# Rebalancing of the depthwise-convolution taps, their tail, and the interleave of step-two matmuls in the feed-forward phase

A Trainium2 kernel in raw Bass for eight cores, reviewed for correctness before it was run.

## The reference

~~~python
import numpy as np
import jax
import jax.numpy as jnp
def _softmax(x, axis=-1):
    return jax.nn.softmax(x, axis=axis)
def _gelu(x):
    return jax.nn.gelu(x, approximate=True)
def _silu(x):
    return jax.nn.silu(x)
def _sigmoid(x):
    return jax.nn.sigmoid(x)
def _layernorm(x, axis=-1, eps=1e-5):
    m = jnp.mean(x, axis=axis, keepdims=True)
    v = jnp.var(x, axis=axis, keepdims=True)
    return (x - m) / jnp.sqrt(v + eps)
def _scatter_add(tgt, idx, src, axis=0):
    return tgt.at[idx].add(src)
def _segment_sum(src, seg, n):
    return jax.ops.segment_sum(src, seg, n)
kernel_name = 'mk_seq_postln_d1_jaxref_1024_6e1247'
def setup_inputs(seed: int = 0):
    np.random.seed(seed)
    _w = jnp.asarray
    def _L0_attn_setup():
        import jax, jax.numpy as jnp
        import numpy as np
        B, L, D = (4, 2048, 1024)
        S = 4096
        DV = 1024
        key = jax.random.key(seed)
        k1, k2, k3 = jax.random.split(key, 3)
        return {'inputs': jax.random.normal(k1, (B, L, D), dtype=jnp.float32), 'key_param_tokens': jax.random.normal(k2, (S, D), dtype=jnp.float32), 'value_param_tokens': jax.random.normal(k3, (S, DV), dtype=jnp.float32)}
    _L0_attn_in = _L0_attn_setup()
    def _L0_ffn_setup():
        import jax, jax.numpy as jnp
        import numpy as np
        B, S, D_MODEL, D_HIDDEN = (4, 2048, 1024, 4096)
        def act_quant(x):
            scale = 127.0 / jnp.clip(jnp.max(jnp.abs(x), axis=-1, keepdims=True), 1e-05)
            return jnp.clip(jnp.round(x * scale), -128, 127) / scale
        def weight_quant(w):
            scale = 1.0 / jnp.clip(jnp.mean(jnp.abs(w)), 1e-05)
            return jnp.clip(jnp.round(w * scale), -1, 1) / scale
        def bit_linear(x, w):
            xq = x + jax.lax.stop_gradient(act_quant(x) - x)
            wq = w + jax.lax.stop_gradient(weight_quant(w) - w)
            return jnp.einsum('bsd,hd->bsh', xq, wq)
        def depthwise_conv1d(x_bcl, w, b):
            y = jax.lax.conv_general_dilated(x_bcl, w, window_strides=(1,), padding=[(1, 1)], dimension_numbers=('NCH', 'OIH', 'NCH'), feature_group_count=x_bcl.shape[1])
            return y + b[None, :, None]
        key = jax.random.key(seed)
        ks = jax.random.split(key, 5)
        lim1 = 1.0 / np.sqrt(D_MODEL)
        lim2 = 1.0 / np.sqrt(D_HIDDEN)
        limc = 1.0 / np.sqrt(3.0)
        return {'x': jax.random.normal(ks[0], (B, S, D_MODEL), dtype=jnp.float32), 'w1': jax.random.uniform(ks[1], (D_HIDDEN, D_MODEL), jnp.float32, -lim1, lim1), 'conv_w': jax.random.uniform(ks[2], (D_HIDDEN, 1, 3), jnp.float32, -limc, limc), 'conv_b': jax.random.uniform(ks[3], (D_HIDDEN,), jnp.float32, -limc, limc), 'w2': jax.random.uniform(ks[4], (D_MODEL, D_HIDDEN), jnp.float32, -lim2, lim2)}
    _L0_ffn_in = _L0_ffn_setup()
    _d = {
        "L0_attn_inputs": _L0_attn_in["inputs"],
        "L0_attn_key_param_tokens": _L0_attn_in["key_param_tokens"],
        "L0_attn_value_param_tokens": _L0_attn_in["value_param_tokens"],
        "L0_ffn_w1": _L0_ffn_in["w1"],
        "L0_ffn_conv_w": _L0_ffn_in["conv_w"],
        "L0_ffn_conv_b": _L0_ffn_in["conv_b"],
        "L0_ffn_w2": _L0_ffn_in["w2"],
    }
    _x0 = _d["L0_attn_inputs"]
    _d["L0_attn_inputs"] = jax.random.normal(jax.random.fold_in(jax.random.key(seed), 1), (16, 2048, 1024), dtype=_x0.dtype)
    del _x0
    return _d
def reference(L0_attn_inputs, L0_attn_key_param_tokens, L0_attn_value_param_tokens, L0_ffn_w1, L0_ffn_conv_w, L0_ffn_conv_b, L0_ffn_w2):
    def _L0_attn_ref(inputs, key_param_tokens, value_param_tokens):
        import jax, jax.numpy as jnp
        import numpy as np
        B, L, D = (4, 2048, 1024)
        S = 4096
        DV = 1024
        scores = jnp.einsum('bld,sd->bls', inputs, key_param_tokens)
        g = jax.nn.gelu(scores, approximate=False)
        l2 = jnp.linalg.norm(g, axis=-1, keepdims=True)
        w = g / l2 * jnp.sqrt(jnp.asarray(g.shape[-1], g.dtype))
        return jnp.einsum('bls,sv->blv', w, value_param_tokens)
    def _L0_ffn_ref(x, w1, conv_w, conv_b, w2):
        import jax, jax.numpy as jnp
        import numpy as np
        B, S, D_MODEL, D_HIDDEN = (4, 2048, 1024, 4096)
        def act_quant(x):
            scale = 127.0 / jnp.clip(jnp.max(jnp.abs(x), axis=-1, keepdims=True), 1e-05)
            return jnp.clip(jnp.round(x * scale), -128, 127) / scale
        def weight_quant(w):
            scale = 1.0 / jnp.clip(jnp.mean(jnp.abs(w)), 1e-05)
            return jnp.clip(jnp.round(w * scale), -1, 1) / scale
        def bit_linear(x, w):
            xq = x + jax.lax.stop_gradient(act_quant(x) - x)
            wq = w + jax.lax.stop_gradient(weight_quant(w) - w)
            return jnp.einsum('bsd,hd->bsh', xq, wq)
        def depthwise_conv1d(x_bcl, w, b):
            y = jax.lax.conv_general_dilated(x_bcl, w, window_strides=(1,), padding=[(1, 1)], dimension_numbers=('NCH', 'OIH', 'NCH'), feature_group_count=x_bcl.shape[1])
            return y + b[None, :, None]
        h = bit_linear(x, w1)
        h = depthwise_conv1d(h.transpose(0, 2, 1), conv_w, conv_b)
        h = h.transpose(0, 2, 1)
        h = jax.nn.silu(h)
        return bit_linear(h, w2)
    x = L0_attn_inputs
    x = _layernorm(x + _L0_attn_ref(x, L0_attn_key_param_tokens, L0_attn_value_param_tokens), axis=-1)
    x = _layernorm(x + _L0_ffn_ref(x, L0_ffn_w1, L0_ffn_conv_w, L0_ffn_conv_b, L0_ffn_w2), axis=-1)
    return x
~~~

## The kernel before

This version passed the check below.

~~~python
import contextlib
import numpy as np
import concourse.bass as bass
import concourse.mybir as mybir
from concourse.ap import AP
from concourse.bass_utils import run_bass_kernel_spmd
F32 = mybir.dt.float32
BF16 = mybir.dt.bfloat16
I32 = mybir.dt.int32
I16 = mybir.dt.int16
I8 = mybir.dt.int8
F8 = mybir.dt.float8e4
AF = mybir.ActivationFunctionType
ALU = mybir.AluOpType
AX = mybir.AxisListType
ENGINES = ("sync", "gpsimd", "vector", "scalar", "tensor")
MAGIC = 12582912.0
def W(*items):
    out = []
    for it in items:
        if it is None:
            continue
        if isinstance(it, tuple) and it and all(
                sub is None or isinstance(sub, tuple) for sub in it):
            for sub in it:
                if sub is not None and sub[1] > 0:
                    out.append(sub)
            continue
        s, v = it
        if v > 0:
            out.append((s, v))
    return tuple(out)
TRUNCATE_AT = None
class Sched:
    def __init__(self):
        self.streams = {e: [] for e in ENGINES}
        self.cnt = {}
        self.seq = 0
        self.sections = {}
    def mark(self, name):
        self.sections[name] = (self.seq, dict(self.cnt))
    def n(self, sem):
        return self.cnt.get(sem, 0)
    def cur(self, sem):
        return (sem, self.cnt.get(sem, 0))
    def op(self, eng, emit, waits=(), inc=None, inc_n=1):
        if inc is not None:
            self.cnt[inc] = self.cnt.get(inc, 0) + inc_n
        co = {}
        for s, v in waits:
            if co.get(s, -1) < v:
                co[s] = v
        self.streams[eng].append(
            (tuple(co.items()), emit, (inc, inc_n) if inc else None, self.seq))
        self.seq += 1
        return (inc, self.cnt[inc]) if inc else None
    def barrier(self):
        f = W(*[(s, v) for s, v in self.cnt.items()])
        for e in ENGINES:
            self.streams[e].append((f, None, None, self.seq))
        self.seq += 1
    def emit(self, block, sems):
        cutoff, fence = None, None
        if TRUNCATE_AT is not None:
            cutoff, fcnt = self.sections[TRUNCATE_AT]
            fence = W(*[(s, v) for s, v in fcnt.items()])
        def run(eng_obj, stream):
            waited = {}
            for waits, emitf, inc, seq in stream:
                if cutoff is not None and seq >= cutoff:
                    continue
                for s, v in waits:
                    if waited.get(s, -1) < v:
                        eng_obj.wait_ge(sems[s], v)
                        waited[s] = v
                if emitf is not None:
                    instr = emitf(eng_obj)
                    if inc is not None:
                        instr.then_inc(sems[inc[0]], inc[1])
            if fence is not None:
                for s, v in fence:
                    if waited.get(s, -1) < v:
                        eng_obj.wait_ge(sems[s], v)
        for name in ENGINES:
            getattr(block, name)((lambda st: (lambda e: run(e, st)))(self.streams[name]))
def build_core(D=1024, S=4096, H=4096, L=2048, Bc=2):
    TA = 512
    T = Bc * L
    d8, s32, h32 = D // 128, S // 128, H // 128
    nA = T // TA
    nT = TA // 128
    nW = T // TA
    nWq = L // TA
    sqrtS = float(np.float32(np.sqrt(S)))
    ndh = max(1, D // 512)
    dw = D // ndh
    nbn = max(1, D // 512)
    UW = 512
    nKc, nVc = 16, 16
    kc_w = S // nKc
    vc_n = s32 // nVc
    assert L % TA == 0 and T % TA == 0 and ndh == 2 and d8 == 8 and h32 == 32
    assert (H * D) & (H * D - 1) == 0
    nc = bass.Bass("TRN2", target_bir_lowering=False)
    x_in = nc.dram_tensor("x", [T, D], F32, kind="ExternalInput").ap()
    xT_in = nc.dram_tensor("xT", [nA, 128, d8 * TA], F32, kind="ExternalInput").ap()
    kT_in = nc.dram_tensor("kT", [nKc, 128, d8 * kc_w], F32, kind="ExternalInput").ap()
    v_in = nc.dram_tensor("v", [128, s32 * D], F32, kind="ExternalInput").ap()
    w1T_in = nc.dram_tensor("w1T", [D, H], F32, kind="ExternalInput").ap()
    w2T_in = nc.dram_tensor("w2T", [H, D], F32, kind="ExternalInput").ap()
    cwb_in = nc.dram_tensor("cwb", [H, 4], F32, kind="ExternalInput").ap()
    out_hbm = nc.dram_tensor("out", [T, D], F32, kind="ExternalOutput").ap()
    y_sc = nc.dram_tensor("y_sc", [T, D], F32, kind="Internal").ap()
    yqT_sc = nc.dram_tensor("yqT_sc", [D, T], BF16, kind="Internal").ap()
    w1T_sc = nc.dram_tensor("w1T_sc", [D, H], F8, kind="Internal").ap()
    w2T_sc = nc.dram_tensor("w2T_sc", [H, D], F8, kind="Internal").ap()
    outer = contextlib.ExitStack()
    sbuf = lambda name, shape, dt=F32: outer.enter_context(nc.sbuf_tensor(name, shape, dt))
    sem_names = (["pe", "ve", "ac", "gp", "qc", "qxT", "qw1", "qw2", "qt", "qh"]
                 + [f"qk{i}" for i in range(nKc)] + [f"qv{i}" for i in range(nVc)]
                 + [f"qx{i}" for i in range(3)] + [f"qy{i}" for i in range(3)]
                 + [f"qq{i}" for i in range(2)] + [f"qg{i}" for i in range(3)]
                 + [f"qs{i}" for i in range(2)] + [f"ql{i}" for i in range(2)]
                 + [f"qo{i}" for i in range(2)])
    sems = {s: outer.enter_context(nc.semaphore(s)) for s in sem_names}
    sc = Sched()
    O = sc.op
    pA = outer.enter_context(nc.psum_tensor("pA", [128, 2048], F32))
    pB = outer.enter_context(nc.psum_tensor("pB", [128, 1536], F32))
    pC = pB[:, 1024:1536]
    pDf = outer.enter_context(nc.psum_tensor("pD", [128, 512], F32))
    pD = pDf.bitcast(BF16)
    identb = sbuf("identb", [128, 128], BF16)
    identf = sbuf("identf", [128, 128], F32)
    ones_c = sbuf("ones_c", [128, 1], F32)
    ones_sq = sbuf("ones_sq", [128, 128], F32)
    ry_all = sbuf("ry_all", [128, T // 128], F32)
    R1 = sbuf("R1", [128, 16384], F32)
    R2 = sbuf("R2", [128, 16384], F32)
    R3 = sbuf("R3", [128, 8192], F32)
    mhalf = sbuf("mhalf", [128, 4], F32)
    cwb_sb = sbuf("cwb_sb", [128, h32 * 4], F32)
    wtot = sbuf("wtot", [128, 2], F32)
    wsc = sbuf("wsc", [128, 2], F32)
    mwv = sbuf("mwv", [128, 2], F32)
    m2s_col = sbuf("m2s_col", [128, 1], F32)
    def ident_init(g, buf):
        return g.affine_select(out=buf[:], in_=buf[:], compare_op=ALU.not_equal,
                               fill=1.0, base=0, pattern=[[-1, 128]],
                               channel_multiplier=1)
    pa = contextlib.ExitStack()
    asb = lambda name, shape, dt=F32: pa.enter_context(nc.sbuf_tensor(name, shape, dt))
    KT = R1.bitcast(BF16)
    W8 = R1.bitcast(F8)
    W1T = W8[:, 0:d8 * H]
    W2T = W8[:, d8 * H:d8 * H + h32 * D]
    V_sb = R2.bitcast(BF16)
    g_sb = R3.bitcast(BF16)
    xT_sb = asb("xT_sb", [128, d8 * TA], BF16)
    z = [asb(f"z{i}", [128, D], F32) for i in range(3)]
    qtmp = asb("qtmp", [128, D // 2], F32)
    yqb = [asb(f"yqb{i}", [128, D], BF16) for i in range(2)]
    yqT_sb = [asb(f"yqT_sb{i}", [128, D], BF16) for i in range(2)]
    sq = [asb(f"sq{i}", [128, TA], F32) for i in range(2)]
    acc = asb("acc", [128, TA], F32)
    wtmp = [asb(f"wtmp{i}", [128, UW], F32) for i in range(3)]
    wqi = asb("wqi", [128, UW], I16)
    wqb = [asb(f"wqb{i}", [128, UW], F8) for i in range(2)]
    nU1 = (d8 * H) // UW
    nU2 = (h32 * D) // UW
    wsum = asb("wsum", [128, nU1 + nU2], F32)
    rl2 = asb("rl2", [128, nT], F32)
    rl2a = asb("rl2a", [128, nT], F32)
    bnst = asb("bnst", [128, nbn * 6], F32)
    mv = asb("mv", [128, 2], F32)
    ve1 = asb("ve1", [128, 1], F32)
    rstd = asb("rstd", [128, 1], F32)
    am = asb("am", [128, 2], F32)
    def load_xT(i):
        return O("gpsimd", lambda g, i=i: g.dma_start(
            out=xT_sb[:], in_=xT_in[i]),
            W(last["xT"]), "qxT", 16)
    last = {k: None for k in ("xT", "mm1", "pC", "pD", "acc", "rl2", "y", "yqT", "ry", "mm2")}
    pA_free = [None] * 4
    pB_free = [None] * 2
    sq_free = [None] * 2
    z_free = [None] * 3
    yqb_free = [None] * 2
    yqTs_free = [None] * 2
    xT_ok = load_xT(0)
    k_ok, v_ok = [], []
    for c in range(nKc):
        k_ok.append(O("gpsimd", lambda g, c=c: g.dma_start(
            out=KT[:, d8 * kc_w * c:d8 * kc_w * (c + 1)], in_=kT_in[c]),
            (), f"qk{c}", 16))
    O("gpsimd", lambda g: g.memset(identb[:], 0.0), (), "gp")
    O("gpsimd", lambda g: ident_init(g, identb), W(sc.cur("gp")), "gp")
    O("gpsimd", lambda g: g.memset(identf[:], 0.0), (), "gp")
    O("gpsimd", lambda g: ident_init(g, identf), W(sc.cur("gp")), "gp")
    for buf, val in ((ones_c, 1.0), (ones_sq, 1.0), (mhalf, -0.5)):
        O("gpsimd", lambda g, b=buf, v=val: g.memset(b[:], v), (), "gp")
    consts_ok = sc.cur("gp")
    for c in range(nVc):
        v_ok.append(O("gpsimd", lambda g, c=c: g.dma_start(
            out=V_sb[:, D * vc_n * c:D * vc_n * (c + 1)],
            in_=v_in[:, D * vc_n * c:D * vc_n * (c + 1)]),
            (), f"qv{c}", 16))
    O("sync", lambda s: s.dma_start(
        out=cwb_sb[:].rearrange("p (c k) -> p c k", c=h32),
        in_=cwb_in.rearrange("(c p) k -> p c k", p=128)), (), "qc", 16)
    cwb_ok = sc.cur("qc")
    x_ld = {}
    def load_x(n):
        b = n % 3
        x_ld[n] = O("gpsimd", lambda s, n=n, b=b: s.dma_start(
            out=z[b][:], in_=x_in[128 * n:128 * (n + 1), :]),
            W(z_free[b]), f"qx{b}", 16)
    units = ([(w1T_in, w1T_sc, r, cc, 0) for r in range(d8) for cc in range(H // UW)]
             + [(w2T_in, w2T_sc, r, cc, 1) for r in range(h32) for cc in range(D // UW)])
    nU = len(units)
    wst = {"ld": 0, "n": 0, "free": [None] * 3, "qfree": [None] * 2, "scale_ok": None}
    w_ld = {}
    def issue_wload():
        u = wst["ld"]
        if u >= 2 * nU:
            return
        wst["ld"] += 1
        src, _, r, cc, _ = units[u % nU]
        b = u % 3
        w_ld[u] = O("sync", lambda s, src=src, r=r, cc=cc, b=b: s.dma_start(
            out=wtmp[b][:], in_=src[128 * r:128 * (r + 1), UW * cc:UW * (cc + 1)]),
            W(wst["free"][b]), f"qg{b}", 16)
    def mean_unit(u):
        b = u % 3
        O("vector", lambda v, b=b, u=u: v.reduce_sum(
            wsum[:, u:u + 1], wtmp[b][:], axis=AX.X, apply_absolute_value=True),
            W(w_ld.pop(u)), "ve")
        wst["free"][b] = sc.cur("ve")
        issue_wload()
    def mean_finalize():
        O("vector", lambda v: v.reduce_sum(wtot[:, 0:1], wsum[:, 0:nU1], axis=AX.X),
          W(sc.cur("ve")), "ve")
        O("vector", lambda v: v.reduce_sum(wtot[:, 1:2], wsum[:, nU1:nU1 + nU2], axis=AX.X),
          W(sc.cur("ve")), "ve")
        O("tensor", lambda t: t.matmul(pC[:, 8:10], ones_sq[:], wtot[:],
                                       start=True, stop=True),
          W(sc.cur("ve"), consts_ok, last["pC"]), "pe")
        O("vector", lambda v: v.tensor_scalar(wtot[:], pC[:, 8:10], 1.0 / (H * D), 1e-5,
                                              ALU.mult, ALU.max), W(sc.cur("pe")), "ve")
        last["pC"] = sc.cur("ve")
        O("vector", lambda v: v.reciprocal(wsc[:], wtot[:]), W(sc.cur("ve")), "ve")
        wst["scale_ok"] = sc.cur("ve")
        O("vector", lambda v: v.reciprocal(mwv[:], wsc[:]), W(sc.cur("ve")), "ve")
        O("vector", lambda v: v.tensor_scalar(m2s_col[:], mwv[:, 1:2], 1.0 / 127.0, None,
                                              ALU.mult), W(sc.cur("ve")), "ve")
        wst["mw_ok"] = sc.cur("ve")
        wst["wq_col_ok"] = sc.cur("ve")
    def tern_unit(u):
        b, qb = u % 3, u % 2
        _, dst, r, cc, col = units[u - nU]
        O("vector", lambda v, b=b, col=col: v.tensor_scalar(
            wqi[:], wtmp[b][:], wsc[:, col:col + 1], None, ALU.mult),
            W(w_ld.pop(u), wst["scale_ok"], sc.cur("ve")), "ve")
        O("vector", lambda v, qb=qb: v.tensor_scalar(
            wqb[qb][:], wqi[:], 1.0, -1.0, ALU.min, ALU.max, saturate=False),
            W(sc.cur("ve"), wst["qfree"][qb]), "ve")
        wst["free"][b] = sc.cur("ve")
        wst["qfree"][qb] = O("sync", lambda s, dst=dst, r=r, cc=cc, qb=qb: s.dma_start(
            out=dst[128 * r:128 * (r + 1), UW * cc:UW * (cc + 1)], in_=wqb[qb][:]),
            W(sc.cur("ve")), f"qs{qb}", 16)
        issue_wload()
    wsteps = ([lambda u=u: mean_unit(u) for u in range(nU)] + [mean_finalize]
              + [lambda u=u: tern_unit(u) for u in range(nU, 2 * nU)])
    def wstep(n=1):
        for _ in range(n):
            if wsteps:
                wsteps.pop(0)()
    def emit_yq(n, q_ok):
        b = n % 2
        for j in range(d8):
            O("tensor", lambda t, j=j, b=b: t.transpose(
                pD[:, 128 * j:128 * (j + 1)],
                yqb[b][:, 128 * j:128 * (j + 1)], identb[:]),
                W(q_ok, last["pD"], consts_ok) if j == 0 else (),
                "pe" if j == d8 - 1 else None)
        yqb_free[b] = sc.cur("pe")
        O("vector", lambda v, b=b: v.tensor_copy(yqT_sb[b][:], pD[:]),
          W(sc.cur("pe"), yqTs_free[b]), "ve")
        last["pD"] = sc.cur("ve")
        yqTs_free[b] = O("gpsimd", lambda s, n=n, b=b: s.dma_start(
            out=yqT_sc.rearrange("(j p) t -> p j t", p=128)[:, :, 128 * n:128 * (n + 1)],
            in_=yqT_sb[b][:].rearrange("p (j t) -> p j t", j=d8)),
            W(sc.cur("ve")), f"qq{b}", 16)
        last["yqT"] = None
    for n in range(3):
        load_x(n)
    wst["free"] = [v_ok[-1]] * 3
    for _ in range(3):
        issue_wload()
    def kcol(ss, j):
        return d8 * kc_w * (128 * ss // kc_w) + kc_w * j + (128 * ss) % kc_w
    pend_yq = []
    later = []
    def ln1(n, tt, zb, ps, banks, mm_ok, rl2_ok):
        t = {}
        def evac():
            O("vector", lambda v: v.scalar_tensor_tensor(
                z[zb][:], ps, rl2[:, tt:tt + 1], z[zb][:],
                ALU.mult, ALU.add), W(mm_ok, rl2_ok, x_ld.pop(n)), "ve")
            t["z"] = sc.cur("ve")
            for free, k in banks:
                free[k] = t["z"]
        def stats():
            for bb in range(nbn):
                O("vector", lambda v, bb=bb: v.bn_stats(
                    bnst[:, 6 * bb:6 * (bb + 1)], z[zb][:, 512 * bb:512 * (bb + 1)]),
                    W(t["z"]), "ve")
        def aggr():
            O("vector", lambda v: v.bn_aggr(mv[:], bnst[:]), W(sc.cur("ve")), "ve")
            O("vector", lambda v: v.tensor_scalar(ve1[:], mv[:, 1:2], 1e-5, None, ALU.add),
              W(sc.cur("ve")), "ve")
            t["mv"] = sc.cur("ve")
            t["rstd"] = O("gpsimd", lambda g: g.tensor_tensor(
                rstd[:], ve1[:], mhalf[:, 0:1], ALU.pow),
                W(sc.cur("ve"), consts_ok), "gp")
        def norm():
            O("vector", lambda v: v.tensor_scalar(
                z[zb][:], z[zb][:], mv[:, 0:1], rstd[:], ALU.subtract, ALU.mult),
                W(t["rstd"], t["z"], t["mv"]), "ve")
            t["y"] = sc.cur("ve")
            t["st"] = O("gpsimd", lambda s: s.dma_start(
                out=y_sc[128 * n:128 * (n + 1), :], in_=z[zb][:]),
                W(t["y"]), f"qy{zb}", 16)
        def maxabs():
            O("vector", lambda v: v.reduce_max(
                am[:, 0:1], z[zb][:], axis=AX.X, apply_absolute_value=True), W(t["y"]), "ve")
        def scales():
            O("vector", lambda v: v.tensor_scalar(am[:, 0:1], am[:, 0:1], 1e-5, None, ALU.max),
              W(sc.cur("ve")), "ve")
            am_ok = sc.cur("ve")
            O("vector", lambda v: v.reciprocal(am[:, 1:2], am[:, 0:1]), W(am_ok), "ve")
            O("vector", lambda v: v.tensor_scalar(
                ry_all[:, n:n + 1], am[:, 0:1], 1.0 / 127.0, None, ALU.mult),
                W(am_ok), "ve")
            O("vector", lambda v: v.tensor_scalar(am[:, 1:2], am[:, 1:2], 127.0, None, ALU.mult),
              W(sc.cur("ve")), "ve")
            t["am"] = sc.cur("ve")
        def quant1(hh):
            sl = slice(512 * hh, 512 * (hh + 1))
            O("vector", lambda v: v.tensor_scalar(
                qtmp[:], z[zb][:, sl], am[:, 1:2], MAGIC, ALU.mult, ALU.add),
                W(sc.cur("ve"), t["am"]), "ve")
            O("vector", lambda v: v.tensor_scalar(
                yqb[n % 2][:, sl], qtmp[:], MAGIC, None, ALU.subtract),
                W(sc.cur("ve"), yqb_free[n % 2]), "ve")
        def done():
            quant1(1)
            z_free[zb] = (t["st"], sc.cur("ve"))
            if n + 3 < nA * nT:
                load_x(n + 3)
            pend_yq.append((n, sc.cur("ve")))
        return [evac, stats, aggr, norm, maxabs, scales, lambda: quant1(0), done]
    def row_norms():
        for c in range(nT):
            O("tensor", lambda t, c=c: t.matmul(
                pC[:, c:c + 1], acc[:, 128 * c:128 * (c + 1)], ones_c[:],
                start=True, stop=True),
                W(acc_ok, last["pC"], consts_ok) if c == 0 else (),
                "pe" if c == nT - 1 else None)
        last["acc"] = sc.cur("pe")
        O("vector", lambda v: v.tensor_scalar(
            rl2a[:], pC[:, 0:nT], 1.0 / S, None, ALU.mult),
            W(sc.cur("pe"), last["rl2"]), "ve")
        last["pC"] = sc.cur("ve")
        last["rl2"] = O("gpsimd", lambda g: g.tensor_tensor(
            rl2[:], rl2a[:], mhalf[:, 0:nT], ALU.pow),
            W(sc.cur("ve"), consts_ok), "gp")
        return last["rl2"]
    def mm2(dst, tt, h, k, free):
        O("tensor", lambda t: t.matmul(
            dst, g_sb[:, k * TA + 128 * tt:k * TA + 128 * (tt + 1)],
            V_sb[:, k * D + dw * h:k * D + dw * (h + 1)],
            start=(k == 0), stop=(k == s32 - 1)),
            W(g_ok[k], v_ok[k // vc_n], free if k == 0 else None),
            "pe" if k == s32 - 1 else None)
    for i in range(nA):
        g_ok = []
        for ss in range(s32):
            b = ss % 2
            lo = 512 * b
            for j in range(d8):
                O("tensor", lambda t, ss=ss, j=j, lo=lo: t.matmul(
                    pB[:, lo:lo + TA],
                    KT[:, kcol(ss, j):kcol(ss, j) + 128],
                    xT_sb[:, j * TA:(j + 1) * TA],
                    start=(j == 0), stop=(j == d8 - 1)),
                    W(xT_ok, k_ok[(128 * ss) // kc_w], pB_free[b]) if j == 0 else (),
                    "pe" if j == d8 - 1 else None)
            mm_ok = sc.cur("pe")
            O("scalar", lambda s, ss=ss, lo=lo: s.activation(
                g_sb[:, ss * TA:(ss + 1) * TA], pB[:, lo:lo + TA], AF.Gelu),
                W(mm_ok, last["mm2"] if ss == 0 and i > 0 else None), "ac")
            pB_free[b] = sc.cur("ac")
            g_ok.append(sc.cur("ac"))
            O("scalar", lambda s, ss=ss, b=b: s.activation(
                sq[b][:], g_sb[:, ss * TA:(ss + 1) * TA], AF.Square),
                W(sc.cur("ac"), sq_free[b]), "ac")
            if ss == 0:
                O("vector", lambda v, b=b: v.tensor_copy(acc[:], sq[b][:]),
                  W(sc.cur("ac"), last["acc"]), "ve")
            else:
                O("vector", lambda v, b=b: v.tensor_tensor(acc[:], acc[:], sq[b][:], ALU.add),
                  W(sc.cur("ac"), acc_ok), "ve")
            acc_ok = sc.cur("ve")
            sq_free[b] = acc_ok
            if later:
                later.pop(0)()
            elif i > 0:
                wstep(1)
            if ss % 8 == 5 and pend_yq:
                emit_yq(*pend_yq.pop(0))
        while later:
            later.pop(0)()
        last["xT"] = sc.cur("pe")
        if i + 1 < nA:
            xT_ok = load_xT(i + 1)
        if i == 0:
            places = [(pA[:, 0:512], pA[:, 512:1024]), (pA[:, 1024:1536], pA[:, 1536:2048]),
                      (pB[:, 0:512], pB[:, 512:1024])]
            pB_old = (pB_free[0], pB_free[1])
            m_ok = {}
            for k in range(s32):
                for tt in range(3):
                    for h in range(ndh):
                        mm2(places[tt][h], tt, h, k, pB_old if tt == 2 else None)
                    m_ok[tt] = sc.cur("pe")
                if k == 3:
                    rl2_ok = row_norms()
            parts = [ln1(tt, tt, tt, ps, banks, m_ok[tt], rl2_ok) for tt, ps, banks in (
                (0, pA[:, 0:D], ((pA_free, 0), (pA_free, 1))),
                (1, pA[:, 1024:1024 + D], ((pA_free, 2), (pA_free, 3))),
                (2, pB[:, 0:D], ((pB_free, 0), (pB_free, 1))))]
            for p in parts:
                p[0]()
            for step in parts[0][1:]:
                step()
            later += parts[1][1:] + parts[2][1:]
        for tt in range(3 if i == 0 else 0, nT):
            n = i * nT + tt
            zb = n % 3
            b0 = 0 if i == 0 else 2 * (tt % 2)
            for h in range(ndh):
                for k in range(s32):
                    mm2(pA[:, 512 * (b0 + h):512 * (b0 + h) + dw], tt, h, k, pA_free[b0 + h])
                mm_ok = sc.cur("pe")
                if h == 0 and len(pend_yq) == 2:
                    emit_yq(*pend_yq.pop(0))
                if tt == 0 and h == 0:
                    rl2_ok = row_norms()
            steps = ln1(n, tt, zb, pA[:, 512 * b0:512 * b0 + D],
                        ((pA_free, b0), (pA_free, b0 + 1)), mm_ok, rl2_ok)
            if tt == nT - 1 and i + 1 < nA:
                if i > 0:
                    wstep(8)
                later += steps
                continue
            for q, step in enumerate(steps):
                step()
                if i > 0 and q in (2, 7):
                    wstep(2)
        last["mm2"] = sc.cur("pe")
    while wsteps:
        wstep(1)
    while pend_yq:
        emit_yq(*pend_yq.pop(0))
    lastmm1 = last["xT"]
    w1_free = W(lastmm1, wst["qfree"][0], wst["qfree"][1])
    w1_ok = O("sync", lambda s: s.dma_start(
        out=W1T[:, 0:d8 * H].rearrange("p (j h) -> p j h", j=d8),
        in_=w1T_sc.rearrange("(j p) h -> p j h", p=128)), w1_free, "qw1", 16)
    w2_ok = O("sync", lambda s: s.dma_start(
        out=W2T[:].rearrange("p (c d) -> p c d", c=h32),
        in_=w2T_sc.rearrange("(c p) d -> p c d", p=128)), w1_free, "qw2", 16)
    pa.close()
    sc.barrier()
    hc = R2
    hcp = hc[:].rearrange("p (c t e) -> p c e t", c=h32 // 2, e=2)
    hct = hc[:].rearrange("p (c t e) -> p t c e", c=h32 // 2, e=2)
    hq = R3.bitcast(BF16)
    nH = 2 * (nW - 1)
    yqTw = sbuf("yqTw", [128, d8 * TA], BF16)
    yqh = sbuf("yqh", [128, d8 * nH], BF16)
    corr = sbuf("corr", [128, nW * h32 * 2], F32)
    Sh = sbuf("Sh", [128, nH], F32)
    shd = sbuf("shd", [128, nH], F32)
    ryw = sbuf("ryw", [128, T // 128], F32)
    S_sb = [sbuf(f"S_sb{i}", [128, TA], F32) for i in range(2)]
    htr = [sbuf(f"htr{i}", [128, TA + 2], F32) for i in range(3)]
    ca = [sbuf(f"ca{i}", [128, TA], F32) for i in range(3)]
    ct = sbuf("ct", [128, TA], F32)
    runmax = sbuf("runmax", [128, TA], F32)
    pm = sbuf("pm", [128, TA], F32)
    diag = pm
    qi = [sbuf(f"qi{i}", [128, 2048], I8) for i in range(2)]
    yw = [sbuf(f"yw{i}", [128, D], F32) for i in range(2)]
    am4 = sbuf("am4", [128, nT], F32)
    s24 = sbuf("s24", [128, nT], F32)
    rh2 = [sbuf(f"rh2{i}", [128, nT], F32) for i in range(2)]
    bst = sbuf("bst", [128, 12], F32)
    mvb = sbuf("mvb", [128, 2], F32)
    veb = sbuf("veb", [128, 1], F32)
    rsb = sbuf("rsb", [128, 1], F32)
    nmr = sbuf("nmr", [128, 1], F32)
    fr = {"yqTw": None, "S0": None, "S1": None, "pD": None, "diag": None, "red": None,
          "hq0": None, "hq1": None, "nmr": None, "rsb": None, "ct": None}
    ms_free = [None, None, None]
    htr_free = [None] * 3
    ca_free = [None] * 3
    hc_free = [None] * h32
    qi_free = [None] * 2
    pA_free = [None, None]
    yw_free = [None, None]
    yl = {}
    S_ok, yq_ok, s2_ok, rh2_ok = {}, {}, {}, {}
    hq_ok = {}
    D1_tok, add_tok = {}, {}
    def load_window(w):
        yq_ok[w] = O("sync", lambda s, w=w: s.dma_start(
            out=yqTw[:].rearrange("p (j t) -> p j t", j=d8),
            in_=yqT_sc.rearrange("(j p) t -> p j t", p=128)[:, :, TA * w:TA * (w + 1)]),
            W(fr["yqTw"]), "qt", 16)
    def load_y(n):
        yl[n] = O("sync", lambda s, n=n: s.dma_start(
            out=yw[n % 2][:], in_=y_sc[128 * n:128 * (n + 1), :]),
            W(yw_free[n % 2]), f"ql{n % 2}", 16)
    def diag_of(src, ready):
        O("vector", lambda v: v.tensor_tensor(
            diag[:].rearrange("p (c t) -> p c t", c=nT),
            identf[:].unsqueeze(1).to_broadcast([128, nT, 128]),
            src.unsqueeze(2).to_broadcast([128, nT, 128]), ALU.mult),
            W(ready, fr["diag"]), "ve")
        return sc.cur("ve")
    def rows_to_all(dst_psum, free_tok, ready):
        fr["diag"] = O("tensor", lambda t: t.matmul(dst_psum, ones_sq[:], diag[:],
                                                    start=True, stop=True),
                       W(ready, free_tok), "pe")
        return fr["diag"]
    def s_prep_a(w):
        return diag_of(ryw[:, nT * w:nT * (w + 1)], ryw_ok)
    def s_prep_b(w, ready):
        ok = rows_to_all(pDf[:], fr["pD"], ready)
        S_ok[w] = O("scalar", lambda s: s.activation(S_sb[w % 2][:], pDf[:], AF.Copy),
                    W(ok, fr[f"S{w % 2}"]), "ac")
        fr["pD"] = S_ok[w]
    load_window(0)
    for n in range(2):
        load_y(n)
    for b in range(1, nW):
        O("sync", lambda s, b=b: s.dma_start(
            out=yqh[:].rearrange("p (j e) -> p j e", j=d8)[:, :, 2 * b - 2:2 * b],
            in_=yqT_sc.rearrange("(j p) t -> p j t", p=128)[:, :, TA * b - 1:TA * b + 1]),
            (), "qh", 16)
    yqh_ok = sc.cur("qh")
    O("vector", lambda v: v.tensor_scalar(ryw[:], ry_all[:], mwv[:, 0:1], None, ALU.mult),
      W(wst["mw_ok"]), "ve")
    ryw_ok = sc.cur("ve")
    O("vector", lambda v: v.memset(corr[:], 0.0), (), "ve")
    for i in range(3):
        O("vector", lambda v, i=i: v.memset(htr[i][:], 0.0), (), "ve")
    zero_ok = sc.cur("ve")
    O("vector", lambda v: v.tensor_scalar(
        shd[:, 0:nH:2], ryw[:, nT - 1:T // 128 - 1:nT], identf[:, 127:128], None, ALU.mult),
        W(ryw_ok), "ve")
    O("vector", lambda v: v.tensor_scalar(
        shd[:, 1:nH:2], ryw[:, nT:T // 128:nT], identf[:, 0:1], None, ALU.mult),
        W(ryw_ok), "ve")
    for b in range(nWq, nW, nWq):
        O("vector", lambda v, b=b: v.memset(shd[:, 2 * b - 2:2 * b], 0.0),
          W(sc.cur("ve")), "ve")
    O("tensor", lambda t: t.matmul(pDf[:, 0:nH], ones_sq[:], shd[:], start=True, stop=True),
      W(sc.cur("ve")), "pe")
    O("vector", lambda v: v.tensor_copy(Sh[:], pDf[:, 0:nH]), W(sc.cur("pe")), "ve")
    sh_ok = sc.cur("ve")
    fr["pD"] = sh_ok
    s_prep_b(0, s_prep_a(0))
    hl_ok = [None] * h32
    corr_w = corr[:].rearrange("p (w c e q) -> p w c e q", w=nW, e=2, q=2)
    def m3(w, c):
        b = c % 2
        lo = 512 * (c % 3)
        for j in range(d8):
            O("tensor", lambda t, c=c, j=j, lo=lo: t.matmul(
                pB[:, lo:lo + TA],
                W1T[:, j * H + 128 * c:j * H + 128 * (c + 1)],
                yqTw[:, j * TA:(j + 1) * TA], start=(j == 0), stop=(j == d8 - 1)),
                W(yq_ok[w], w1_ok, ms_free[c % 3]) if j == 0 else (),
                "pe" if j == d8 - 1 else None)
        ok = sc.cur("pe")
        if w == 0:
            for j in range(d8):
                O("tensor", lambda t, c=c, j=j: t.matmul(
                    pA[:, 1024 + 512 * b:1024 + 512 * b + nH],
                    W1T[:, j * H + 128 * c:j * H + 128 * (c + 1)],
                    yqh[:, j * nH:(j + 1) * nH], start=(j == 0), stop=(j == d8 - 1)),
                    W(yqh_ok, hl_ok[c - 2] if c >= 2 else None) if j == 0 else (),
                    "pe" if j == d8 - 1 else None)
        hok = sc.cur("pe")
        if c == h32 - 1:
            fr["yqTw"] = ok
        hb = c % 3
        O("vector", lambda v, lo=lo, hb=hb: v.tensor_tensor(
            htr[hb][:, 1:TA + 1], pB[:, lo:lo + TA], S_sb[w % 2][:], ALU.mult),
            W(ok, S_ok[w], htr_free[hb], zero_ok), "ve")
        ms_free[c % 3] = sc.cur("ve")
        D1_tok[c] = sc.cur("ve")
        if c == h32 - 1:
            fr[f"S{w % 2}"] = sc.cur("ve")
        if w == 0:
            o = 1024 + 512 * b
            for e, tap, w0 in ((0, 0, 1), (1, 2, 0)):
                hl_ok[c] = O("vector", lambda v, c=c, e=e, tap=tap, w0=w0, o=o:
                             v.scalar_tensor_tensor(
                                 corr_w[:, w0:w0 + nW - 1, c // 2, e, c % 2],
                                 pA[:, o + e:o + nH:2],
                                 cwb_sb[:, 4 * c + tap:4 * c + tap + 1], Sh[:, e:nH:2],
                                 ALU.mult, ALU.mult),
                             W(hok, sh_ok, zero_ok, cwb_ok), "ve")
            if c == h32 - 1:
                pA_free[1] = sc.cur("ve")
    def tap_mid(c):
        return c % 3 == 1
    def taps(c):
        hb, cb2 = c % 3, c % 3
        O("scalar", lambda s: s.activation(
            ca[cb2][:], htr[hb][:, 0:TA], AF.Identity,
            scale=cwb_sb[:, 4 * c:4 * c + 1], bias=cwb_sb[:, 4 * c + 3:4 * c + 4]),
            W(D1_tok[c], cwb_ok, ca_free[cb2]), "ac")
        a1 = sc.cur("ac")
        O("scalar", lambda s: s.activation(
            hcp[:, c // 2, c % 2, :], htr[hb][:, 2:TA + 2], AF.Identity,
            scale=cwb_sb[:, 4 * c + 2:4 * c + 3], bias=0.0),
            W(hc_free[c]), "ac")
        if tap_mid(c):
            O("scalar", lambda s: s.activation(
                ct[:], htr[hb][:, 1:TA + 1], AF.Identity,
                scale=cwb_sb[:, 4 * c + 1:4 * c + 2], bias=0.0),
                W(fr["ct"]), "ac")
        return a1, sc.cur("ac")
    def add_taps(c, a1, a2):
        hb, cb2 = c % 3, c % 3
        d2 = None
        if not tap_mid(c):
            d2 = O("vector", lambda v: v.scalar_tensor_tensor(
                ca[cb2][:], htr[hb][:, 1:TA + 1], cwb_sb[:, 4 * c + 1:4 * c + 2], ca[cb2][:],
                ALU.mult, ALU.add), W(a1, D1_tok[c]), "ve")
        htr_free[hb] = (d2, a2)
        slot = hcp[:, c // 2, c % 2, :]
        add_tok[c] = O("gpsimd", lambda g: g.tensor_tensor(slot, ca[cb2][:], slot, ALU.add),
                       W(d2, a2), "gp")
        ca_free[cb2] = add_tok[c]
        if tap_mid(c):
            add_tok[c] = O("gpsimd", lambda g: g.tensor_tensor(slot, ct[:], slot, ALU.add),
                           W(add_tok[c]), "gp")
            fr["ct"] = add_tok[c]
    silu_tok = {}
    def silu(w, c0, nc_):
        edge = hc[:].rearrange("p (c t e) -> p c t e", e=2, t=TA)[
            :, c0 // 2:(c0 + nc_) // 2, 0:TA:TA - 1, :]
        e_ok = O("gpsimd", lambda g: g.tensor_tensor(
            edge, corr_w[:, w, c0 // 2:(c0 + nc_) // 2, :, :], edge, ALU.add),
            W(add_tok[c0 + nc_ - 1], hl_ok[c0 + nc_ - 1]), "gp")
        silu_tok[c0 + nc_] = O("scalar", lambda s: s.activation(
            hc[:, TA * c0:TA * (c0 + nc_)], hc[:, TA * c0:TA * (c0 + nc_)], AF.Silu),
            W(e_ok), "ac")
    def part_max(c0, nc_, t0, t1, dst):
        O("vector", lambda v: v.tensor_reduce(
            dst[:, t0:t1], hct[:, t0:t1, c0 // 2:(c0 + nc_) // 2, :], axis=AX.XY, op=ALU.max,
            apply_absolute_value=True),
            W(silu_tok[c0 + nc_], fr["red"], fr["diag"], sc.cur("ve")), "ve")
    def join_max():
        O("vector", lambda v: v.tensor_tensor(runmax[:], pm[:], runmax[:], ALU.max),
          W(sc.cur("ve")), "ve")
    def finals_b(w, red_ok):
        for c in range(nT):
            O("tensor", lambda t, c=c: t.transpose(
                pDf[:, 128 * c:128 * (c + 1)], runmax[:, 128 * c:128 * (c + 1)], identf[:]),
                W(red_ok, fr["pD"]) if c == 0 else (), "pe" if c == nT - 1 else None)
        fr["red"] = sc.cur("pe")
        O("vector", lambda v: v.reduce_max(
            am4[:], pDf[:].rearrange("p (c t) -> p c t", c=nT), axis=AX.X),
            W(sc.cur("pe")), "ve")
        fr["pD"] = sc.cur("ve")
        O("vector", lambda v: v.tensor_scalar(am4[:], am4[:], 1e-5, None, ALU.max),
          W(sc.cur("ve")), "ve")
        am_ok = sc.cur("ve")
        O("vector", lambda v: v.reciprocal(s24[:], am4[:]), W(am_ok), "ve")
        O("vector", lambda v: v.tensor_scalar(s24[:], s24[:], 127.0, None, ALU.mult),
          W(sc.cur("ve")), "ve")
        s24_ok = sc.cur("ve")
        d_ok = diag_of(s24[:], s24_ok)
        O("vector", lambda v, w=w: v.tensor_scalar(
            rh2[w % 2][:], am4[:], m2s_col[:], None, ALU.mult), W(am_ok), "ve")
        rh2_ok[w] = sc.cur("ve")
        return d_ok
    def finals_c(w, ready):
        s2_ok[w] = rows_to_all(pDf[:], fr["pD"], ready)
    NG = 8
    def quant(w, half, g):
        k = (half * (h32 // NG) + g) % 2
        hw = TA // 2
        o = hw * half
        src = hcp[:, NG // 2 * g:NG // 2 * (g + 1), :, o:o + hw]
        dst = hq[:].rearrange("p (c t) -> p c t", c=h32)[:, NG * g:NG * (g + 1), o:o + hw]
        O("vector", lambda v, k=k, src=src, o=o: v.tensor_tensor(
            qi[k][:].rearrange("p (c e t) -> p c e t", c=NG // 2, e=2), src,
            pDf[:, o:o + hw].unsqueeze(1).unsqueeze(1).to_broadcast([128, NG // 2, 2, hw]),
            ALU.mult),
            W(s2_ok[w], qi_free[k]), "ve")
        d5 = sc.cur("ve")
        if half == 1:
            for c in range(NG * g, NG * (g + 1)):
                hc_free[c] = d5
            fr["pD"] = d5
        qi_free[k] = O("scalar", lambda s, k=k, dst=dst: s.activation(
            dst, qi[k][:].rearrange("p (c t) -> p c t", c=NG), AF.Copy),
            W(d5, fr[f"hq{half}"]), "ac")
        hq_ok[(w, half, g)] = qi_free[k]
    due = []
    def mm4(w, tt, k):
        pr = tt % 2
        half = tt // 2
        for h in range(ndh):
            O("tensor", lambda t, k=k, h=h, tt=tt, pr=pr: t.matmul(
                pA[:, 1024 * pr + 512 * h:1024 * pr + 512 * (h + 1)],
                hq[:, TA * k + 128 * tt:TA * k + 128 * (tt + 1)],
                W2T[:, D * k + dw * h:D * k + dw * (h + 1)],
                start=(k == 0), stop=(k == h32 - 1)),
                W(hq_ok[(w, half, k // NG)], w2_ok,
                  pA_free[pr] if k == 0 else None) if h == 0 else (),
                "pe" if k == h32 - 1 and h == ndh - 1 else None)
        if k == h32 - 1:
            if tt % 2 == 1:
                fr[f"hq{half}"] = sc.cur("pe")
            due.extend(ln2(w, tt, sc.cur("pe")))
    def ln2(w, tt, mm_ok):
        n = nT * w + tt
        pr, yb = tt % 2, n % 2
        t = {}
        def evac():
            O("vector", lambda v: v.scalar_tensor_tensor(
                yw[yb][:], pA[:, 1024 * pr:1024 * pr + D], rh2[w % 2][:, tt:tt + 1], yw[yb][:],
                ALU.mult, ALU.add), W(mm_ok, rh2_ok[w], yl.pop(n)), "ve")
            pA_free[pr] = sc.cur("ve")
        def stats():
            ev = sc.cur("ve")
            for bb in range(2):
                O("vector", lambda v, bb=bb: v.bn_stats(
                    bst[:, 6 * bb:6 * (bb + 1)], yw[yb][:, 512 * bb:512 * (bb + 1)]),
                    W(ev), "ve")
        def aggr():
            O("vector", lambda v: v.bn_aggr(mvb[:], bst[:]), W(sc.cur("ve")), "ve")
            t["mv"] = sc.cur("ve")
            O("vector", lambda v: v.tensor_scalar(veb[:], mvb[:, 1:2], 1e-5, None, ALU.add),
              W(t["mv"]), "ve")
            t["rs"] = O("gpsimd", lambda g: g.tensor_tensor(
                rsb[:], veb[:], mhalf[:, 0:1], ALU.pow), W(sc.cur("ve"), fr["rsb"]), "gp")
        def norm():
            O("vector", lambda v: v.scalar_tensor_tensor(
                nmr[:], mvb[:, 0:1], -1.0, rsb[:], ALU.mult, ALU.mult),
                W(t["rs"], t["mv"], fr["nmr"]), "ve")
            o_ok = O("scalar", lambda s: s.activation(
                yw[yb][:], yw[yb][:], AF.Identity, scale=rsb[:], bias=nmr[:]),
                W(sc.cur("ve"), t["rs"]), "ac")
            fr["rsb"] = fr["nmr"] = o_ok
            yw_free[yb] = O("sync", lambda s: s.dma_start(
                out=out_hbm[128 * n:128 * (n + 1), :], in_=yw[yb][:]), W(o_ok), f"qo{yb}", 16)
            if n + 2 < nW * nT:
                load_y(n + 2)
        return [evac, stats, aggr, norm]
    def step_due(n=1):
        for _ in range(n):
            if due:
                due.pop(0)()
    def take(mm, n):
        for _ in range(n):
            if mm:
                mm4(*mm.pop(0))
    for w in range(-1, nW):
        mm = [(w, tt, k) for tt in range(nT) for k in range(h32)] if w >= 0 else []
        halves = [0, 1, 2, 3] if w >= 0 else []
        if w + 1 == nW:
            take(mm, 8)
            for g in halves:
                quant(w, 1, g)
                take(mm, 8)
                step_due()
            while mm:
                take(mm, 8)
                step_due()
            step_due(len(due))
            break
        w1 = w + 1
        prev = []
        if halves:
            quant(w, 1, halves.pop(0))
        for c in range(h32):
            if c < 4:
                take(mm, 8)
            elif c >= 6:
                take(mm, 1 + (c % 2))
            m3(w1, c)
            prev.append((c,) + taps(c))
            if len(prev) == 3:
                add_taps(*prev.pop(0))
            if c >= 6 and c % 4 == 2:
                silu(w1, c - 6, 4)
            if c in (12, 20, 28):
                part_max(c - 12, 8, 0, TA // 2, runmax if c == 12 else pm)
            if c in (13, 21, 29):
                part_max(c - 13, 8, TA // 2, TA, runmax if c == 13 else pm)
                if c > 13:
                    join_max()
            if c % 2 == 1 and halves:
                quant(w, 1, halves.pop(0))
            if c == 9 and w1 + 1 < nW:
                s_ready = s_prep_a(w1 + 1)
            if c == 10 and w1 + 1 < nW:
                s_prep_b(w1 + 1, s_ready)
            if c >= 2:
                step_due()
        silu(w1, 28, 2)
        add_taps(*prev.pop(0))
        add_taps(*prev.pop(0))
        silu(w1, 30, 2)
        if w1 + 1 < nW:
            load_window(w1 + 1)
        part_max(24, 4, 0, TA, pm)
        join_max()
        take(mm, 8)
        part_max(28, 2, 0, TA, pm)
        join_max()
        step_due(2)
        part_max(30, 2, 0, TA, pm)
        join_max()
        take(mm, 20)
        d_ok = finals_b(w1, sc.cur("ve"))
        take(mm, 8)
        finals_c(w1, d_ok)
        step_due(2)
        take(mm, 12)
        quant(w1, 0, 0)
        step_due(1)
        quant(w1, 0, 1)
        step_due(1)
        take(mm, len(mm))
        quant(w1, 0, 2)
        step_due(1)
        quant(w1, 0, 3)
    sc.streams["sync"].append((W(sc.cur("qo0"), sc.cur("qo1")), None, None, sc.seq))
    sc.seq += 1
    with nc.Block() as block:
        sc.emit(block, sems)
    outer.close()
    return nc
_NC_CACHE = {}
def get_program(key=(1024, 4096, 4096, 2048, 2)):
    if key not in _NC_CACHE:
        _NC_CACHE[key] = build_core(*key)
    return _NC_CACHE[key]
def kernel(L0_attn_inputs, L0_attn_key_param_tokens, L0_attn_value_param_tokens,
           L0_ffn_w1, L0_ffn_conv_w, L0_ffn_conv_b, L0_ffn_w2):
    x = np.ascontiguousarray(np.asarray(L0_attn_inputs, dtype=np.float32))
    k = np.asarray(L0_attn_key_param_tokens, dtype=np.float32)
    v = np.ascontiguousarray(np.asarray(L0_attn_value_param_tokens, dtype=np.float32))
    w1 = np.asarray(L0_ffn_w1, dtype=np.float32)
    w2 = np.asarray(L0_ffn_w2, dtype=np.float32)
    S, D = k.shape
    kT = np.ascontiguousarray(k.reshape(16, S // 16, D // 128, 128).transpose(0, 3, 2, 1)
                              .reshape(16, 128, -1))
    v = np.ascontiguousarray(v.reshape(S // 128, 128, D).transpose(1, 0, 2).reshape(128, -1))
    w1T = np.ascontiguousarray(w1.T)
    w2T = np.ascontiguousarray(w2.T)
    cw = np.asarray(L0_ffn_conv_w, dtype=np.float32).reshape(-1, 3)
    cb = np.asarray(L0_ffn_conv_b, dtype=np.float32).reshape(-1, 1)
    cwb = np.ascontiguousarray(np.concatenate([cw, cb], axis=1))
    B, L, D = x.shape
    ncores = 8
    bc = B // ncores
    nc_prog = get_program((D, k.shape[0], w1.shape[0], L, bc))
    in_maps = []
    for c in range(ncores):
        xc = np.ascontiguousarray(x[bc * c:bc * (c + 1)].reshape(bc * L, D))
        in_maps.append({
            "x": xc,
            "xT": np.ascontiguousarray(xc.reshape(bc * L // 512, 512, D // 128, 128)
                                       .transpose(0, 3, 2, 1).reshape(bc * L // 512, 128, -1)),
            "kT": kT, "v": v, "w1T": w1T, "w2T": w2T, "cwb": cwb,
        })
    res = run_bass_kernel_spmd(nc_prog, in_maps, core_ids=list(range(ncores)))
    out = np.concatenate(
        [r["out"].reshape(bc, L, D) for r in res.results], axis=0)
    return out
~~~

## The change

The change shifts convolution work between ScalarE, VectorE and GpSimd. Every odd hidden chunk below 30 now has its middle tap computed on ScalarE and added on GpSimd, while the last two chunks finish wholly on VectorE. One partial max, the scale preparation and the layernorm steps move to less busy places, and more second matmuls are held back to keep TensorE fed through the row-max tail. The mean-times-rstd product of the second layernorm becomes a plain `tensor_scalar`.

~~~diff
--- before.py
+++ after.py
@@ -627,16 +627,20 @@
                              W(hok, sh_ok, zero_ok, cwb_ok), "ve")
             if c == h32 - 1:
                 pA_free[1] = sc.cur("ve")
     def tap_mid(c):
-        return c % 3 == 1
+        return c % 2 == 1 and c < h32 - 2
+    def all_vector(c):
+        return c >= h32 - 2
     def taps(c):
         hb, cb2 = c % 3, c % 3
         O("scalar", lambda s: s.activation(
             ca[cb2][:], htr[hb][:, 0:TA], AF.Identity,
             scale=cwb_sb[:, 4 * c:4 * c + 1], bias=cwb_sb[:, 4 * c + 3:4 * c + 4]),
             W(D1_tok[c], cwb_ok, ca_free[cb2]), "ac")
         a1 = sc.cur("ac")
+        if all_vector(c):
+            return a1, a1
         O("scalar", lambda s: s.activation(
             hcp[:, c // 2, c % 2, :], htr[hb][:, 2:TA + 2], AF.Identity,
             scale=cwb_sb[:, 4 * c + 2:4 * c + 3], bias=0.0),
             W(hc_free[c]), "ac")
@@ -652,10 +656,16 @@
         if not tap_mid(c):
             d2 = O("vector", lambda v: v.scalar_tensor_tensor(
                 ca[cb2][:], htr[hb][:, 1:TA + 1], cwb_sb[:, 4 * c + 1:4 * c + 2], ca[cb2][:],
                 ALU.mult, ALU.add), W(a1, D1_tok[c]), "ve")
+        slot = hcp[:, c // 2, c % 2, :]
+        if all_vector(c):
+            add_tok[c] = O("vector", lambda v: v.scalar_tensor_tensor(
+                slot, htr[hb][:, 2:TA + 2], cwb_sb[:, 4 * c + 2:4 * c + 3], ca[cb2][:],
+                ALU.mult, ALU.add), W(d2, hc_free[c]), "ve")
+            htr_free[hb] = ca_free[cb2] = add_tok[c]
+            return
         htr_free[hb] = (d2, a2)
-        slot = hcp[:, c // 2, c % 2, :]
         add_tok[c] = O("gpsimd", lambda g: g.tensor_tensor(slot, ca[cb2][:], slot, ALU.add),
                        W(d2, a2), "gp")
         ca_free[cb2] = add_tok[c]
         if tap_mid(c):
@@ -665,11 +675,12 @@
     silu_tok = {}
     def silu(w, c0, nc_):
         edge = hc[:].rearrange("p (c t e) -> p c t e", e=2, t=TA)[
             :, c0 // 2:(c0 + nc_) // 2, 0:TA:TA - 1, :]
-        e_ok = O("gpsimd", lambda g: g.tensor_tensor(
+        eng, sem = ("vector", "ve") if all_vector(c0) else ("gpsimd", "gp")
+        e_ok = O(eng, lambda g: g.tensor_tensor(
             edge, corr_w[:, w, c0 // 2:(c0 + nc_) // 2, :, :], edge, ALU.add),
-            W(add_tok[c0 + nc_ - 1], hl_ok[c0 + nc_ - 1]), "gp")
+            W(add_tok[c0 + nc_ - 1], hl_ok[c0 + nc_ - 1]), sem)
         silu_tok[c0 + nc_] = O("scalar", lambda s: s.activation(
             hc[:, TA * c0:TA * (c0 + nc_)], hc[:, TA * c0:TA * (c0 + nc_)], AF.Silu),
             W(e_ok), "ac")
     def part_max(c0, nc_, t0, t1, dst):
@@ -764,10 +775,10 @@
               W(t["mv"]), "ve")
             t["rs"] = O("gpsimd", lambda g: g.tensor_tensor(
                 rsb[:], veb[:], mhalf[:, 0:1], ALU.pow), W(sc.cur("ve"), fr["rsb"]), "gp")
         def norm():
-            O("vector", lambda v: v.scalar_tensor_tensor(
-                nmr[:], mvb[:, 0:1], -1.0, rsb[:], ALU.mult, ALU.mult),
+            O("vector", lambda v: v.tensor_scalar(
+                nmr[:], mvb[:, 0:1], rsb[:], -1.0, ALU.mult, ALU.mult),
                 W(t["rs"], t["mv"], fr["nmr"]), "ve")
             o_ok = O("scalar", lambda s: s.activation(
                 yw[yb][:], yw[yb][:], AF.Identity, scale=rsb[:], bias=nmr[:]),
                 W(sc.cur("ve"), t["rs"]), "ac")
@@ -806,44 +817,46 @@
         for c in range(h32):
             if c < 4:
                 take(mm, 8)
             elif c >= 6:
-                take(mm, 1 + (c % 2))
+                take(mm, 1)
             m3(w1, c)
             prev.append((c,) + taps(c))
             if len(prev) == 3:
                 add_taps(*prev.pop(0))
             if c >= 6 and c % 4 == 2:
                 silu(w1, c - 6, 4)
             if c in (12, 20, 28):
                 part_max(c - 12, 8, 0, TA // 2, runmax if c == 12 else pm)
-            if c in (13, 21, 29):
+            if c in (13, 21):
                 part_max(c - 13, 8, TA // 2, TA, runmax if c == 13 else pm)
                 if c > 13:
                     join_max()
             if c % 2 == 1 and halves:
                 quant(w, 1, halves.pop(0))
             if c == 9 and w1 + 1 < nW:
                 s_ready = s_prep_a(w1 + 1)
-            if c == 10 and w1 + 1 < nW:
+            if c == 12 and w1 + 1 < nW:
                 s_prep_b(w1 + 1, s_ready)
-            if c >= 2:
+            if 2 <= c < 28:
                 step_due()
         silu(w1, 28, 2)
         add_taps(*prev.pop(0))
         add_taps(*prev.pop(0))
         silu(w1, 30, 2)
         if w1 + 1 < nW:
             load_window(w1 + 1)
+        part_max(16, 8, TA // 2, TA, pm)
+        join_max()
         part_max(24, 4, 0, TA, pm)
         join_max()
-        take(mm, 8)
+        take(mm, 12)
         part_max(28, 2, 0, TA, pm)
         join_max()
         step_due(2)
         part_max(30, 2, 0, TA, pm)
         join_max()
-        take(mm, 20)
+        take(mm, 32)
         d_ok = finals_b(w1, sc.cur("ve"))
         take(mm, 8)
         finals_c(w1, d_ok)
         step_due(2)
~~~

## The check

The check is the build for the chip, then a run in the instruction-level simulator with its race detector on. The run must end, and the outputs must be finite and agree with the reference within bounds. The ways it can end:

A. it passes
B. a data race: two accesses to the same memory (SBUF, PSUM or DRAM) that nothing orders, a PSUM bank conflict among them
C. a semaphore race: a wait that different increments can meet, or an increment or clear that is not ordered with a wait and can change what the wait sees
D. deadlock or hang: instructions wait on each other for ever, whether the build finds the cycle, the simulator stops, or the run times out
E. NaN or inf turns up in an output or on the way
F. wrong values: finite, but they differ from the reference by more than the check allows
G. a read of memory that was never written or still holds another tile's data, or an access out of bounds
H. the build refuses the kernel: no space, an operand or instruction that the hardware rules do not allow, or a check of the builder such as low-precision accumulation
I. the chip stops the program with an error

## The review, before the run

All waits come from tokens recorded while the program is emitted. A token is therefore only as good as the emission order, and each changed buffer is checked against that order.

**`ct`, one [128, 512] buffer (least trust).**
- ScalarE writes it in `taps(c)` under `W(fr["ct"])`. GpSimd reads it in `add_taps(c)`, which then sets `fr["ct"] = add_tok[c]`.
- The loop runs `prev.append((c,) + taps(c))` and only then `if len(prev) == 3: add_taps(*prev.pop(0))`. So `add_taps(c-2)` is emitted after `taps(c)`.
- Old rule, c = 1, 4, 7: `add_taps(1)` is emitted at c = 3, before `taps(4)`, so the token is current.
- New rule, c = 1, 3, 5: `taps(3)` is emitted before `add_taps(1)`. In the first window `fr["ct"]` is still None, so the write for chunk 3 carries no `ct` wait at all. At c = 5 the token is `add_tok[1]`, while the value to protect belongs to chunk 3. Each write is one use behind, up to c = 29.

Another edge might cover this by chance.
- `taps(3)` also waits for `ca_free[0]`, which is `add_tok[0]`. GpSimd's order is add(0), add(1), ct-add(1), so that wait ends two instructions before the read of `ct`.
- `D1_tok[3]` leads back to `htr_free[0]`, which holds chunk 0's `d2` and `a2`.
- `hc_free[3]` is a VectorE token from quantisation and is None in the first window.
- In the first window `due` is empty, so no layernorm step makes VectorE wait on `gp`. The first `silu` comes at c = 6.

Nothing orders GpSimd's read of `ct` for chunk 1 before ScalarE's write for chunk 3. The Trainium skill's architecture overview says the engines run in parallel and synchronise only through semaphores. If ScalarE gets ahead, chunk 1 receives chunk 3's middle tap.

**`htr` and `ca` for chunks 30 and 31.** Safe. The final VectorE op waits for `d2`, and `d2` waits for `a1`, so `add_tok` covers ScalarE's read of `htr` and both reads of `ca`. `W` accepts the bare token.

**`hc` slots 30 and 31.** Safe. VectorE writes them under `hc_free[c]`, set by `quant(w, 1, 3)` at c = 5. The edge add on VectorE waits for `add_tok[31]`, and `Silu` waits for `e_ok`, now on `ve`. `silu(w1, 28, 2)` still uses GpSimd on a disjoint pair.

**`pm`, which is also `diag`.** Safe. `s_prep_a` writes it at c = 9 and the matmul reads it at c = 12. The maxima at 12 and 13 go to `runmax`. The first `pm` maximum, at c = 20, waits for `fr["diag"]`.

**Moved partial max.** Safe. `silu_tok[24]` exists from c = 26. Both halves of chunks 16–23 are in `pm` before the first `join_max` after the loop.

**Matmul counts.** Safe. 32 + 26 + 12 + 32 + 8 + 12 = 122, and `take(mm, len(mm))` takes the last 6. Token block 1 ends at index 63 inside `take(mm, 12)`. `step_due(2)` evacuates it before index 96 reuses that PSUM pair. Block 0 is evacuated in the loop before index 64. `fr["hq0"]` is set before `quant(w1, 0, 0)`.

**Layernorm steps.** Safe. `due` is first in, first out, so `load_y(n + 2)` in `norm` precedes the evacuation that pops it.

**Deadlock.** Every wait names an instruction emitted earlier, and streams keep emission order, so no cycle can form.

**Build and numerics.** `tensor_scalar` with one pointer scalar and one immediate is already used in `quant1`. The new `scalar_tensor_tensor` has ordinary SBUF operands and a strided fp32 output. The edge shapes are unchanged. `-mean * rstd` is the same product.

Chances: A 4%, B 90%, C 1%, D 1%, E 0.5%, F 2.5%, G 0.3%, H 0.5%, I 0.2%.

Forecast: B

## The result

The version failed with a data race.

~~~text
RaceCondition: Single-core race (core 0)
WRITE(ct) without proper synchronization with prior op WRITE(ct) which is Activation instruction #518, but this WRITE is only synchronized with Activation instructions through #515.
Prior Instruction I-8570 : ACT Activation out=[dt.float32@ct_set:[[512, 128], [1, 512]]] in=[dt.float32@htr1_set+1:[[514, 128], [1, 512]], 0, dt.float32@cwb_sb_set+5:[[128, 128], [1, 1]], 0] func=ActivationFunctionType.Identity  update:S[ac]++1
Current Instruction I-8578 : ACT Activation out=[dt.float32@ct_set:[[512, 128], [1, 512]]] in=[dt.float32@htr0_set+1:[[514, 128], [1, 512]], 0, dt.float32@cwb_sb_set+13:[[128, 128], [1, 1]], 0] func=ActivationFunctionType.Identity  update:S[ac]++1
~~~

## The repair

A later version passed the same check. Against the failing version:

~~~diff
--- before.py
+++ after.py
@@ -820,9 +820,9 @@
             elif c >= 6:
                 take(mm, 1)
             m3(w1, c)
+            if len(prev) == 2:
+                add_taps(*prev.pop(0))
             prev.append((c,) + taps(c))
-            if len(prev) == 3:
-                add_taps(*prev.pop(0))
             if c >= 6 and c % 4 == 2:
                 silu(w1, c - 6, 4)
             if c in (12, 20, 28):
~~~

## Why

The fault is a stale token for the single buffer `ct`. ScalarE writes `ct` in `taps(c)` under `W(fr["ct"])`. GpSimd reads it in `add_taps(c)`, which then sets `fr["ct"] = add_tok[c]`. A token protects the next write only if that `add_taps` call has already been emitted.

The main loop emits `prev.append((c,) + taps(c))` first, and only then `if len(prev) == 3:` followed by `add_taps(*prev.pop(0))`. So `add_taps(c-2)` follows `taps(c)` in the same trip.

- Under `return c % 3 == 1`, writes of `ct` in a window lay three chunks apart. `add_taps(1)` came at c = 3 and `taps(4)` at c = 4.
- Under `return c % 2 == 1 and c < h32 - 2`, they lie two apart. `taps(3)` comes just before `add_taps(1)`.

In the first window `fr["ct"]` is therefore still None when `taps(3)` is emitted, and `W` drops it.

The message names exactly this pair. The scale offsets are `cwb_sb_set+5` and `cwb_sb_set+13`. The scale slice starts at `4 * c + 1`, so these are c = 1 and c = 3.

The ScalarE counts agree, counting from one:
- The attention phase issues 8 × 32 × 2 = 512 activations, and `s_prep_b(0, ...)` issues #513.
- Chunk 0 issues #514 and #515. Chunk 1 issues #516, #517 and #518, and #518 is its `ct` write.
- Chunk 3's `ct` write inherits only what ScalarE waited for earlier. That includes `D1_tok[3]`, which waits for `htr_free[0]`, and `ca_free[0]`, which is `add_tok[0]`. Both lead to chunk 0's `a2`, which is #515.

This gives "only synchronized with Activation instructions through #515".

The tool prints a write against a write. The same missing edge also leaves GpSimd's read of chunk 1's `ct` unordered before chunk 3's write. The run stopped at the printed pair, so that second conflict is read from the code.

For c = 3, 5, ..., 29 no other wait could supply the order of that read. Every wait names an instruction emitted earlier, and the read of chunk c−2 is emitted later than the write of chunk c. The first `ct` write of each later window is safe, because `add_taps(29)` is emitted at c = 31.

The repair puts `if len(prev) == 2:` and `add_taps(*prev.pop(0))` ahead of the append. The pops fall in the same trips as before, and two entries still remain after the loop. Within a trip `taps` emits only ScalarE work, and `add_taps` only VectorE and GpSimd work. No engine's instruction order changes.

`ca_free` is unaffected too, since chunks c−2 and c use different buffers. What changes is the token the `ct` write reads. `taps(3)` now waits for the GpSimd add that read chunk 1's `ct`, and that add waits for chunk 1's first GpSimd add, which waited for `a2`, #518. One token closes both conflicts, so the repair is a cure and does not merely silence the check.

Nothing else in the change is involved. The `all_vector` path, the edge add on VectorE, the `tensor_scalar` form of `nmr`, the moved partial max, the `take` counts, the later `s_prep_b` and the range for `step_due` all remain in the version that passed.

The evidence does not show whether the values actually came out wrong, since the run ended at the race.

## On a chip

The fault could do harm on a chip: if ScalarE gets ahead, GpSimd adds some or all of chunk 3's middle tap into chunk 1, which gives finite wrong values. This rests on the code and on the Trainium skill's architecture overview, by which engines run in parallel and are ordered only by semaphores. No chip run is shown, so it is open whether the timing would let the two overlap, and whether the printed same-engine write pair alone would do damage.

## The review in hindsight

The review was right in letter and in cause. The deciding step was comparing emission order under the two rules: "`taps(3)` is emitted before `add_taps(1)`. In the first window `fr["ct"]` is still None". It then tested the edges that might have ordered the accesses by chance. Among them it found that `D1_tok[3]` leads back to chunk 0's `a2`, which is the #515 in the message.

Two points were less exact. It forecast the conflict as GpSimd's read against ScalarE's write, while the tool printed the two ScalarE writes. The same missing token explains both, but the write pair was not mentioned. It also said each write is one use behind without noting that c = 1 of each later window holds a current token, since `add_taps(29)` is emitted at c = 31.

The search for accidental edges could have been shorter. Its own remark that "Every wait names an instruction emitted earlier" already rules out any wait that covers a read emitted after the write.

## What to carry to other kernels

Where waits are tokens recorded during emission, a buffer's reader must be emitted before the next writer of that buffer if that writer is to wait for the reader's token. When a change makes a buffer's use more frequent, write out the emission order of two consecutive uses and check that the first use's release is recorded before the second use's write reads it. A token that is None or one use old produces no build error. Here the race detector showed it, and swapping two emission steps was enough to make the token current.
